# Mamba selective-scan block with SwiGLU feed-forward and post-layer norms

A Trainium2 kernel in raw Bass, and a series of changes to it. Each change is traced through the code, then its result is given.

The kernel works batch by batch, and each batch's scan has 32 groups: 2 halves times 4 chunks make 8 quads, each with 4 blocks. ACT computes a decay per group, GpSimd multiplies the inputs, DVE scans each group into `state` and weighs each quad with `c_ps`, and PE sums the weighted states in `y_ps`. Around these scans the dense jobs of the neighbouring batches (projections, convolution, feed-forward, norms) are placed at fixed steps of the ACT and DVE loops and in the rows of `PLAN` on PE, sharing three PSUM banks. Counting semaphores order the work: `decay_ready` and `scanned` for decays, `weighted_ready`, `c_ready` and `summed` for quads, `full` and `taken` for the dense banks.

## The inputs

The reference program's inputs, by name, type and shape:

~~~text
L0_attn_x: float32 [8, 512, 128]
L0_attn_norm_w: float32 [128]
L0_attn_in_proj_w: float32 [512, 128]
L0_attn_conv_w: float32 [256, 1, 4]
L0_attn_conv_b: float32 [256]
L0_attn_x_proj_w: float32 [96, 256]
L0_attn_dt_proj_w: float32 [256, 64]
L0_attn_dt_proj_b: float32 [256]
L0_attn_A_log: float32 [256, 16]
L0_attn_D: float32 [256]
L0_attn_out_proj_w: float32 [128, 256]
L0_ffn_w_gate: int32 [384, 128]
L0_ffn_w_up: int32 [384, 128]
L0_ffn_w_down: int32 [128, 384]
~~~

## The kernel

This version passes the check below. Parts that the changes do not touch are left out, as marked.

~~~python
import concourse.bass as bass
from concourse import mybir
from contextlib import ExitStack
def mamba_swiglu_postln(nc, x, norm_w, in_w, conv_w, conv_b, xp_w, dt_w, dt_b, a_log, d_skip, out_w,
                        gate_w, up_w, down_w, out):
    f32, f32r, i32 = mybir.dt.float32, mybir.dt.float32r, mybir.dt.int32
    ALU, ACT, AX = mybir.AluOpType, mybir.ActivationFunctionType, mybir.AxisListType
    P = 128
    B, T, M = x.shape
    TILES = T // P
    DI = out_w.shape[1]
    HALVES = DI // P
    NS = a_log.shape[1]
    R = dt_w.shape[1]
    TAPS = conv_w.shape[2]
    NL = 4
    DB = P // NL
    BLOCKS = P // DB
    CHUNKS = NS // NL
    QUADS = HALVES * CHUNKS
    GROUPS = BLOCKS * QUADS
    HID = gate_w.shape[0] // P
    XB = R + NS
    XC = XB + NS
    WSCALE = 1.0 / 127.0
    SILU2 = WSCALE * WSCALE * WSCALE / 2
    EPS = 1e-5
    DECAYS = 4
    ctx = ExitStack()
    with ctx:
        def sb(name, shape, dt=f32):
            return ctx.enter_context(nc.sbuf_tensor(name, shape, dt))
        def pair(name, shape, dt=f32):
            return [sb(f"{name}{i}", shape, dt) for i in range(2)]
        def pb(name):
            return ctx.enter_context(nc.psum_tensor(name, [P, T], f32))
        def sem(name):
            return ctx.enter_context(nc.semaphore(name))
# ... lines 39 to 57 left out
        gather = sb("gather", [P, DB])
        spread = sb("spread", [P, BLOCKS, P])
        powm = sb("powm", [P, B * TILES])
        x_all = sb("x_all", [P, B * TILES, M])
# ... lines 62 to 66 left out
        z_abs, z_pos, z_e, z_wm, z_ln = [sb(f"z_{n}", [P, HALVES, T]) for n in ("abs", "pos", "e", "wm", "ln")]
        z_w, delta, du = z_abs, z_ln, z_wm
        xd = pair("xd", [XC, T])
        u = pair("u_", [P, HALVES, T])
        sres = pair("sres", [P, HALVES, T])
        delta_rep = sb("delta_rep", [P, HALVES, BLOCKS, T])
        du_rep = sb("du_rep", [P, HALVES, BLOCKS, T])
        b_rep = pair("b_rep", [P, CHUNKS, T])
        y_out = pair("y_out", [P, TILES, M])
        prod_all = sb("prod", [P, 2, BLOCKS, T])
        prod = [prod_all[:, i, :, :] for i in range(2)]
        state = sb("state", [P, BLOCKS, T])
        weighted = pair("weighted", [P, BLOCKS, T])
        x_sq = prod_all[:, :, :, :].rearrange("p a c f -> p (a c f)")
        def room(buf):
            flat, at = buf.rearrange("p c t -> p (c t)"), [0]
            def cut(rows, cols, dt=f32):
                at[0] += cols
                assert at[0] <= BLOCKS * T
                return flat[0:rows, at[0] - cols:at[0]].bitcast(dt)
            return cut
        cut = room(state[:, :, :])
        in_raw = cut(P, 2 * HALVES * M).rearrange("p (c m) -> p c m", m=M)
        xp_raw, dt_raw = cut(XC, DI), cut(P, HALVES * R).rearrange("p (h r) -> p h r", r=R)
        al_raw, out_raw = cut(HALVES * BLOCKS, DB * NS), cut(M, DI)
        al_q = sb("al_q", [HALVES * BLOCKS, CHUNKS, P])
        cut = room(weighted[0][:, :, :])
        gate_raw, up_raw = [cut(P, HID * M, i32).rearrange("p (b m) -> p b m", m=M) for _ in range(2)]
        down_raw = cut(M, HID * P, i32)
        cut = room(weighted[1][:, :, :])
        gate_f, up_f = [cut(P, HID * M).rearrange("p (b m) -> p b m", m=M) for _ in range(2)]
        down_f = cut(M, HID * P)
        cut = room(delta_rep[:, 0, :, :])
        in_tap = cut(P, HALVES * TAPS * M).rearrange("p (h j m) -> p h j m", h=HALVES, j=TAPS)
        g = sb("g", [P, HALVES, T])
        r1 = sb("r1", [P, TILES, M])
# ... lines 103 to 109 left out
        x1_t = sb("x1_t", [M, T])
        g_th = sb("g_th", [P, 2, T])
        g_act = sb("g_act", [P, HID, T])
        st2 = sb("st2", [P, TILES, 6])
        mv2 = sb("mv2", [P, TILES, 2])
        ve2 = sb("ve2", [P, TILES])
        nm2 = sb("nm2", [P, TILES])
        nmr2 = sb("nmr2", [P, TILES])
        rs2 = sb("rs2", [P, TILES])
        decay_ps = [pb(f"decay_ps{i}") for i in range(DECAYS - 1)]
        decay = decay_ps + [sb("decay_sb", [P, T])]
        c_ps = pb("c_ps")
        y_ps = pb("y_ps")
        dense_ps = [pb(f"dense_ps{i}") for i in range(3)]
        ld_x0 = sem("ld_x0")
        ld_x = sem("ld_x")
        ld_in = sem("ld_in")
        ld_xp = sem("ld_xp")
        ld_cw = sem("ld_cw")
        ld_nw = sem("ld_nw")
# ... lines 130 to 187 left out
        PLAN = [["C", "S", "h", "xs0", "proj"],
# ... lines 189 to 195 left out
        BANK = {"h": 0, "xs0": 1, "proj": 2, "xs1": 0, "res0": 2, "res1": 1, "xd": 0, "z0": 2, "z1": 1, "x1": 0,
                "gate0": 1, "up0": 2, "gate1": 0, "up1": 1, "gate2": 2, "up2": 0, "b0": 1, "b1": 2,
                "down": 0, "b2": 1, "b3": 2}
        ALL_JOBS = [name for quad in PLAN for name in quad if name in BANK]
        OUT_JOBS = [n for n in ALL_JOBS if n in ("proj", "x1", "down") or n[:-1] in ("gate", "up")]
        IN_JOBS = [n for n in ALL_JOBS if n not in OUT_JOBS]
        HEAD_JOBS = ["h", "xs0", "xs1", "res0", "xd", "res1", "z0", "z1", "b1", "b0", "b2", "b3"]
        def jobs_of(k):
            return HEAD_JOBS if k < 0 else IN_JOBS if k < 1 else OUT_JOBS if k > B - 2 else ALL_JOBS
        class Iteration:
            def __init__(self, k0, ahead=0):
                self.k0, self.ahead = k0, ahead
                self.scan = 0 <= k0 < B
                self.ins = k0 < B - 1
                self.outs = k0 > 0
                self.now, self.next = k0 % 2, (k0 + 1) % 2
                self.names = jobs_of(k0)
                earlier = [n for k in range(-1, k0) for n in jobs_of(k)]
                self.before = [sum(BANK[n] == b for n in earlier) for b in range(3)]
            def count(self, each, batch, n):
                return each * (self.k0 + batch) + n + each * self.ahead
            def wait(self, eng, s, each, batch, n):
                if each * (self.k0 + batch) + n > 0:
                    eng.wait_ge(s, self.count(each, batch, n))
            def job_count(self, name, less=0):
                mine = [n for n in self.names if BANK[n] == BANK[name]]
                at = self.before[BANK[name]] + mine.index(name) + 1 - less
                return at, at + sum(b == BANK[name] for b in BANK.values()) * self.ahead
            def wait_full(self, eng, name):
                eng.wait_ge(full[BANK[name]], self.job_count(name)[1])
            def wait_taken(self, eng, name):
                eng.wait_ge(taken[BANK[name]], self.job_count(name)[1])
            def wait_free(self, eng, name):
                at, value = self.job_count(name, 1)
                if at > 0:
                    eng.wait_ge(taken[BANK[name]], value)
            def ps(self, name):
                return dense_ps[BANK[name]]
            def take(self, ins, name):
                ins.then_inc(taken[BANK[name]], 1)
        def run(eng, iteration):
            for k in (-1, 0):
                iteration(Iteration(k))
            with eng.Fori(0, (B - 2) // 2) as i:
                for k in (1, 2):
                    iteration(Iteration(k, 2 * i))
            for k in (B - 1, B):
                iteration(Iteration(k))
        block = ctx.enter_context(nc.Block())
        @block.sync
        def _(sp):
# ... lines 247 to 257 left out
            def replicate(dst, src, h, c, landed):
                rows = src[c * DB:(c + 1) * DB, h, :].unsqueeze(1).broadcast_to([DB, NL, T])
                sp.dma_start(dst[:, h, c, :], rows).then_inc(landed[h][c], 16)
            def iteration(it):
                def value(v):
                    return v if isinstance(v, int) else sp.snap(v)
# ... lines 264 to 284 left out
                if it.outs:
                    rows = y_rows[row:row + T, :] if isinstance(row, int) else y_rows[bass.ds(row, T), :]
                    sp.wait_ge(taken[BANK["down"]], done)
                    sp.dma_start(rows.rearrange("(i t) m -> t i m", t=P), y_out[it.next][:, :, :]
# ... lines 289 to 293 left out
        def _(pe):
            mm, turn = pe.matmul, pe.transpose
            pe.wait_ge(ident_ready, 1)
            for h in range(HALVES):
# ... lines 298 to 301 left out
            def early_weights():
                for h in range(HALVES):
                    last = turn(decay_ps[2][:, h * P:(h + 1) * P], in_raw[:, HALVES + h, :], ident[:, :])
                last.then_inc(wt_turned, 1)
                pe.wait_ge(ld_xp, 32)
                for h in range(HALVES):
                    turn(c_ps[:, h * P:h * P + XC], xp_raw[:, h * P:(h + 1) * P], ident[0:XC, 0:XC])
                    last = turn(c_ps[0:R, (2 + h) * P:(3 + h) * P], dt_raw[:, h, :], ident[:, :])
                last.then_inc(wt_turned, 1)
            def late_weights():
# ... lines 312 to 320 left out
                pe.wait_ge(wt_taken, 4)
                for ps, w in ((decay_ps[1], lambda b: down_f[:, b * P:(b + 1) * P]),
                              (decay_ps[2], lambda b: up_f[:, b, :]), (c_ps, lambda b: gate_f[:, b, :])):
                    for b in range(HID):
                        last = turn(ps[:, b * P:(b + 1) * P], w(b), ident[:, :])
                    last.then_inc(wt_turned, 1)
            def spread_delta(n):
                if n in (1, 2):
                    pe.wait_ge(wt_taken, 4 + n)
                if n == 3:
                    pe.wait_ge(scanned, 1)
                mm(decay_ps[n % 3][:, :], spread[:, n, :], delta[:, 0, :], start=True, stop=True
                   ).then_inc(delta_spread, 1)
            def spread_c(it, quad):
                it.wait(pe, weighted_ready, QUADS, 0, quad)
                mm(c_ps[:, :], pick[:, CHUNKS + quad % CHUNKS, :], xd[it.now][:, :], start=True, stop=True
                   ).then_inc(c_ready, 1)
            def sum_states(it, quad, batch=0):
                h, q = quad // CHUNKS, quad % CHUNKS
                it.wait(pe, weighted_ready, QUADS, batch, quad + 1)
                if q == 0:
                    it.wait(pe, g_ready, HALVES, batch, h)
                    side = it.now if batch == 0 else it.next
                    mm(y_ps[:, :], skip_t[:, h, :], u[side][:, h, :], start=True, stop=False)
                for c in range(BLOCKS):
                    last = mm(y_ps[DB * c:DB * c + DB, :], gather[:, :], weighted[quad % 2][:, c, :],
                              start=False, stop=(q == CHUNKS - 1), tile_position=(0, DB * c))
                last.then_inc(summed, 1)
            def job(it, name):
                ps, kind, n = it.ps(name), name, 0
                if name != "x1" and name[-1].isdigit():
                    kind, n = name[:-1], int(name[-1])
                it.wait_free(pe, name)
                if kind == "h":
                    it.wait(pe, hx_ready, 1, 1, 1)
                    for i in range(TILES):
                        last = turn(ps[:, i * P:(i + 1) * P], hx[:, i, :], ident[:, :])
                elif kind == "xs":
                    if n == 0:
                        it.wait_taken(pe, "h")
                        if it.k0 == -1:
                            pe.wait_ge(pad_ready, 1)
                    for j in range(TAPS):
                        last = mm(ps[:, :], tap_t[:, n, j, :], h_t[:, j:j + T], start=(j == 0), stop=(j == TAPS - 1))
                elif kind == "res":
                    last = mm(ps[:, :], res_t[:, n, :], h_t[:, TAPS - 1:], start=True, stop=True)
                elif kind == "xd":
                    it.wait_taken(pe, "xs0")
                    it.wait_taken(pe, "xs1")
                    for h in range(HALVES):
                        last = mm(ps[0:XC, :], xb_t[:, h, :], u[it.next][:, h, :],
                                  start=(h == 0), stop=(h == HALVES - 1))
                elif kind == "z":
                    it.wait_taken(pe, "xd")
                    last = mm(ps[:, :], dt_t[:, n, :], xd[it.next][0:R, :], start=True, stop=True)
                elif kind == "b":
                    last = mm(ps[:, :], pick[:, n, :], xd[it.next][:, :], start=True, stop=True)
                elif kind == "proj":
                    it.wait(pe, g_ready, HALVES, -1, HALVES)
                    for i in range(TILES):
                        for h in range(HALVES):
                            mm(ps[:, i * P:(i + 1) * P], g[:, h, i * P:(i + 1) * P], out_t[:, h, :],
                               start=(h == 0), stop=False)
                        at = (it.k0 - 1 + it.ahead) * TILES + i
                        xk = x_all[:, at, :] if isinstance(at, int) else x_all[:, bass.ds(at, 1), :]
                        last = mm(ps[:, i * P:(i + 1) * P], twice[:, :], xk, start=False, stop=True)
                elif kind == "x1":
                    it.wait(pe, x1_ready, 1, -1, 1)
                    for i in range(TILES):
                        last = turn(ps[:, i * P:(i + 1) * P], x1[:, i, :], ident[:, :])
                elif kind in ("gate", "up"):
                    if name == "gate0":
                        it.wait_taken(pe, "x1")
                    last = mm(ps[:, :], (gate_t if kind == "gate" else up_t)[:, n, :], x1_t[:, :], start=True, stop=True)
                elif kind == "down":
                    it.wait_taken(pe, f"up{HID - 1}")
                    for i in range(TILES):
                        for b in range(HID):
                            mm(ps[:, i * P:(i + 1) * P], g_act[:, b, i * P:(i + 1) * P], down_t[:, b, :],
                               start=(b == 0), stop=False)
                        last = mm(ps[:, i * P:(i + 1) * P], ident[:, :], x1[:, i, :], start=False, stop=True)
                last.then_inc(full[BANK[name]], 1)
            def iteration(it):
                if it.k0 == -1:
                    for name in it.names:
# ... lines 406 to 415 left out
                        if name == "b0":
                            pe.wait_ge(spread_made, 1)
                            pe.wait_ge(delta_ready, 1)
                            spread_delta(0)
                        job(it, name)
                        if name == "b0":
                            spread_delta(1)
                            spread_delta(2)
                    return
                if it.k0 == 0:
                    spread_delta(3)
                    pe.wait_ge(skip_ready, 1)
                    pe.wait_ge(wt_taken, 6)
                    pe.wait_ge(late_taken, 2)
                for quad, names in enumerate(PLAN):
                    for name in names:
                        if name == "C":
                            if it.scan:
                                spread_c(it, quad)
                        elif name == "S":
                            if quad > 0 and it.scan:
                                sum_states(it, quad - 1)
                            if quad == 0 and it.outs:
                                sum_states(it, QUADS - 1, -1)
                        elif name in it.names:
                            job(it, name)
            run(pe, iteration)
        @block.scalar
        def _(act):
            A = act.activation
# ... lines 446 to 451 left out
            act.dma_start(al_raw[:, :], a_log.rearrange("(b d) n -> b (d n)", d=DB)).then_inc(ld_out, 16)
            act.dma_start(out_raw[:, :], out_w).then_inc(ld_out, 16)
            act.wait_ge(ld_cw, 16)
            A(a_exp[:, 0:1], cw[:, 0, 0:1], ACT.Silu)
            def exp_decay(it, n):
                h, q, c = n // (CHUNKS * BLOCKS), n // BLOCKS % CHUNKS, n % BLOCKS
                spread_first = it.k0 == 0 and n < BLOCKS
                if spread_first:
                    act.wait_ge(delta_spread, n + 1)
                if it.k0 == 0 and n == BLOCKS:
                    act.wait_ge(decay_ready, BLOCKS)
                if q == (1 if it.k0 == 0 and h == 0 else 0):
                    it.wait(act, delta_in[h][c], 16, 0, 16)
                last = n - DECAYS if n >= DECAYS else (GROUPS - 1 - n) // DECAYS * DECAYS + n - GROUPS
                it.wait(act, scanned, GROUPS, 0, last + 1)
                col = (q * HALVES + h) * BLOCKS + c
                A(decay[n % DECAYS][:, :], decay_ps[n % 3][:, :] if spread_first else delta_rep[:, h, c, :],
                  ACT.Exp, scale=a_neg[:, col:col + 1]).then_inc(decay_ready, 1)
            def shift_scale(it, mv, mv_ready, ve, nm, ve_ready):
                it.wait(act, mv_ready, 1, -1, 1)
                A(ve[:, :], mv[:, :, 1], ACT.Copy, bias=EPS)
                A(nm[:, :], mv[:, :, 0], ACT.Copy, scale=-1.0).then_inc(ve_ready, 1)
            def normalise(it, dst, r, rs, nmr, shift_ready):
                it.wait(act, shift_ready, 1, -1, 1)
                for i in range(TILES):
                    last = A(dst[:, i, :], r(i), ACT.Identity, scale=rs[:, i:i + 1], bias=nmr[:, i:i + 1])
                return last
            def scale_x(it):
                for i in range(TILES):
                    at = (it.k0 + 1 + it.ahead) * TILES + i
                    xk = x_all[:, at, :] if isinstance(at, int) else x_all[:, bass.ds(at, 1), :]
                    rk = x_rs[:, at:at + 1] if isinstance(at, int) else x_rs[:, bass.ds(at, 1)]
                    last = A(hx[:, i, :], xk, ACT.Copy, scale=rk)
                last.then_inc(hx_ready, 1)
            def silu(it, name, dst, h):
                it.wait_full(act, f"{name}{h}")
                it.take(A(dst[it.next][:, h, :], it.ps(f"{name}{h}")[:, :], ACT.Silu,
                          bias=cb[:, h:h + 1] if name == "xs" else 0.0), f"{name}{h}")
            def z_parts(it, h):
                name = f"z{h}"
                it.wait_full(act, name)
                A(z_abs[:, h, :], it.ps(name)[:, :], ACT.Abs, bias=dtb[:, h:h + 1]).then_inc(z_step, 1)
                it.take(A(z_pos[:, h, :], it.ps(name)[:, :], ACT.Relu, bias=dtb[:, h:h + 1]), name)
            def take_b(it, q):
                it.wait_full(act, f"b{q}")
                it.take(A(b_rep[it.next][:, q, :], it.ps(f"b{q}")[:, :], ACT.Copy), f"b{q}")
            def dense(it, step):
                if it.ins:
                    if step == 0:
                        if it.k0 == 0:
                            act.wait_ge(rs_ready, 2)
                        scale_x(it)
                    if step == 2:
                        it.wait_full(act, "h")
                        it.take(A(h_t[:, TAPS - 1:], it.ps("h")[:, :], ACT.Copy, scale=nw[:, 0:1]), "h")
                    if step == 10:
                        it.wait(act, g_ready, HALVES, -1, HALVES)
                        for name, dst in (("xs", u), ("res", sres)):
                            for h in range(HALVES):
                                silu(it, name, dst, h)
                    if step == 13:
                        it.wait_full(act, "xd")
                        it.take(A(xd[it.next][:, :], it.ps("xd")[0:XC, :], ACT.Copy), "xd")
                    if step in (15, 16):
                        if step == 15:
                            it.wait(act, delta_ready, HALVES, 0, HALVES)
                        z_parts(it, step - 15)
                    if step == 17:
                        it.wait(act, z_step, 4, 1, 2)
                        A(z_e[:, :, :], z_abs[:, :, :], ACT.Exp, scale=-1.0
                          ).then_inc(z_step, 1)
                    if step == 18:
                        it.wait(act, z_step, 4, 1, 3)
                        A(z_w[:, :, :], z_e[:, :, :], ACT.Copy, bias=1.0).then_inc(z_step, 1)
                    if step == 19:
                        it.wait(act, prod_ready, QUADS, 0, CHUNKS + 1)
                        it.wait(act, z_step, 4, 1, 4)
                        A(z_wm[:, :, :], z_w[:, :, :], ACT.Copy, bias=-1.0).then_inc(wm_ready, 1)
                    if step == 22:
                        it.wait(act, z_step, 4, 1, 3)
                        A(z_ln[:, :, :], z_e[:, :, :], ACT.Ln, bias=1.0).then_inc(ln_ready, 1)
                    for q, at in enumerate((23, 24, 27, 28)):
                        if step == at:
                            take_b(it, q)
                if it.outs:
                    if step == 6:
                        it.wait_full(act, "proj")
                        it.take(A(r1[:, :, :], it.ps("proj")[:, :].rearrange("p (i m) -> p i m", m=M), ACT.Copy), "proj")
                    if step == 9:
                        shift_scale(it, mv1, mv1_ready, ve1, nm1, ve1_ready)
                    if step == 12:
                        normalise(it, x1, lambda i: r1[:, i, :], rs1, nmr1, shift1_ready).then_inc(x1_ready, 1)
                    if step == 16:
                        it.wait_full(act, "x1")
                        it.take(A(x1_t[:, :], it.ps("x1")[:, :], ACT.Copy), "x1")
                    for b, at in enumerate((18, 19, 21)):
                        if step == at:
                            it.wait_full(act, f"gate{b}")
                            A(g_th[:, b % 2, :], it.ps(f"gate{b}")[:, :], ACT.Tanh, scale=WSCALE / 2
                              ).then_inc(g_th_ready, 1)
                    if step == 29:
                        shift_scale(it, mv2, mv2_ready, ve2, nm2, ve2_ready)
                    if step == 31:
                        act.wait_ge(y_free[it.next], 16 + 16 * ((it.k0 - 1) // 2) + 8 * it.ahead)
                        ps = it.ps("down")
# ... lines 557 to 582 left out
            def late_copies():
                act.wait_ge(wt_turned, 8)
                A(gate_t[:, :, :].rearrange("p b h -> p (b h)"), c_ps[:, 0:HID * P], ACT.Copy).then_inc(late_taken, 1)
                A(out_t[:, :, :].rearrange("p h m -> p (h m)"), y_ps[:, P:(1 + HALVES) * P], ACT.Copy
                  ).then_inc(late_taken, 1)
                for q in (2, 3):
                    take_b(Iteration(-1), q)
            def iteration(it):
                if it.k0 == -1:
                    head(it)
                    return
                if it.scan:
                    exp_decay(it, 0)
                for n in range(GROUPS):
                    if it.scan and n + 1 < GROUPS:
                        exp_decay(it, n + 1)
                    if it.k0 == 0 and n == 1:
                        late_copies()
                    dense(it, n)
            run(act, iteration)
        @block.gpsimd
        def _(pool):
            TT = pool.tensor_tensor
# ... lines 606 to 620 left out
            pool.wait_ge(ms_ready, 1)
            TT(x_rs[:, 0:TILES], x_ms[:, 0:TILES], powm[:, 0:TILES], ALU.pow).then_inc(rs_ready, 1)
            pool.memset(spread[:, :, :], 0.0).then_inc(spread_set, 1)
            pool.wait_ge(spread_set, 1)
            sel(out=spread[:], in_=spread[:], compare_op=ALU.not_equal, fill=1.0, base=0,
                pattern=[[-DB, BLOCKS], [-1, DB], [0, NL]], channel_multiplier=1).then_inc(spread_made, 1)
            def late_setup():
                pool.wait_ge(ld_ffn, 48)
                pool.tensor_copy(gate_f[:], gate_raw[:]).then_inc(ffn_float, 1)
                pool.tensor_copy(up_f[:], up_raw[:]).then_inc(ffn_float, 1)
                pool.tensor_copy(down_f[:], down_raw[:]).then_inc(ffn_float, 1)
                pool.wait_ge(ms_ready, 2)
                TT(x_rs[:, TILES:], x_ms[:, TILES:], powm[:, TILES:], ALU.pow).then_inc(rs_ready, 1)
            def multiply(it, quad):
                h, q = quad // CHUNKS, quad % CHUNKS
                it.wait(pool, scanned, GROUPS, 0, BLOCKS * (quad - 1))
                if q == 0:
                    for c in range(BLOCKS):
                        it.wait(pool, du_in[h][c], 16, 0, 16)
                if quad == 0:
                    prev = Iteration(it.k0 - 1, it.ahead)
                    prev.wait_taken(pool, "b2")
                    prev.wait_taken(pool, "b3")
                b = b_rep[it.now][:, q, :].unsqueeze(1).broadcast_to([P, BLOCKS, T])
                TT(prod[quad % 2][:, :, :], du_rep[:, h, :, :], b, ALU.mult).then_inc(prod_ready, 1)
            def error(it, h):
                it.wait(pool, wm_ready, 1, 1, 1)
                TT(z_wm[:, h, :], z_e[:, h, :], z_wm[:, h, :], ALU.subtract).then_inc(soft_step, 1)
            def soften(it, h):
                it.wait(pool, ln_ready, 1, 1, 1)
                TT(z_ln[:, h, :], z_ln[:, h, :], z_pos[:, h, :], ALU.add).then_inc(soft_step, 1)
                it.wait(pool, soft_step, 4, 1, 3 + h)
                TT(delta[:, h, :], z_ln[:, h, :], z_wm[:, h, :], ALU.add).then_inc(delta_ready, 1)
            def scale_u(it, h):
                it.wait(pool, delta_ready, HALVES, 1, h + 1)
                if h == HALVES - 1:
                    it.wait(pool, decay_ready, GROUPS, 0, GROUPS)
                TT(du[:, h, :], delta[:, h, :], u[it.next][:, h, :], ALU.mult).then_inc(du_ready, 1)
            def scale_shift(it, ve, nm, ve_ready, rs, nmr, rs_ready_, shift_ready):
                it.wait(pool, ve_ready, 1, -1, 1)
                TT(rs[:, :], ve[:, :], powm[:, 0:TILES], ALU.pow).then_inc(rs_ready_, 1)
                it.wait(pool, rs_ready_, 1, -1, 1)
                TT(nmr[:, :], nm[:, :], rs[:, :], ALU.mult).then_inc(shift_ready, 1)
            def iteration(it):
                if it.k0 == -1:
# ... lines 666 to 668 left out
                    for c in (2, 3):
                        pool.wait_ge(du_in[0][c], 16)
                        TT(prod[0][:, c, :], du_rep[:, 0, c, :], b_rep[0][:, 0, :], ALU.mult
                           ).then_inc(third_ready if c == 2 else prod_ready, 1)
                    return
                for quad in range(1, QUADS):
# ... lines 675 to 702 left out
        def _(dve):
            TT, TS, STT = dve.tensor_tensor, dve.tensor_scalar, dve.scalar_tensor_tensor
            def mean_square(n, lo, hi):
                flat = x_all[:, lo:hi, :].rearrange("p t m -> p (t m)")
                TT(x_sq[:, lo * M:hi * M], flat, flat, ALU.mult).then_inc(ms_step, 1)
                dve.wait_ge(ms_step, 2 * n - 1)
                dve.tensor_reduce(out=x_ss[:, lo:hi], in_=x_sq[:, lo * M:hi * M].rearrange("p (t m) -> p t m", m=M),
                                  op=ALU.add, axis=AX.X).then_inc(ms_step, 1)
                dve.wait_ge(ms_step, 2 * n)
                TS(x_ms[:, lo:hi], x_ss[:, lo:hi], 1.0 / M, EPS, ALU.mult, ALU.add).then_inc(ms_ready, 1)
# ... lines 713 to 732 left out
            def late_setup():
                dve.wait_ge(ld_vec, 16 * 3)
                dve.wait_ge(ident_ready, 1)
                for h in range(HALVES):
                    last = TS(skip_t[:, h, :], ident[:, :], dsk[:, h:h + 1], None, ALU.mult)
                TS(twice[:, :], ident[:, :], 2.0, None, ALU.mult).then_inc(skip_ready, 1)
                dve.wait_ge(ld_out, 32)
                dve.tensor_copy(al_q[:, :, :].rearrange("b q (d n) -> b q d n", n=NL),
                                al_raw[:, :].rearrange("b (d q n) -> b q d n", q=CHUNKS, n=NL)).then_inc(al_sorted, 1)
                dve.wait_ge(ld_x, 16)
                mean_square(2, TILES, B * TILES)
            def relu_z(it, h):
                dve.wait_ge(z_step, 2 * h + 1)
                it.wait_full(dve, f"z{h}")
                it.take(TS(z_pos[:, h, :], it.ps(f"z{h}")[:, :], dtb[:, h:h + 1], 0.0, ALU.add, ALU.max), f"z{h}")
            def take_b(it, q):
                it.wait_full(dve, f"b{q}")
                it.take(dve.tensor_copy(b_rep[0][:, q, :], it.ps(f"b{q}")[:, :]), f"b{q}")
            def soften_first(it):
                relu_z(it, 0)
                dve.wait_ge(z_step, 2)
                TS(z_wm[:, 0, :], z_e[:, 0, :], 1.0, -1.0, ALU.add, ALU.add).then_inc(soft_step, 1)
                dve.wait_ge(soft_step, 1)
                TT(z_wm[:, 0, :], z_e[:, 0, :], z_wm[:, 0, :], ALU.subtract).then_inc(soft_step, 1)
                dve.wait_ge(ln0_ready, 1)
                it.wait_taken(dve, "z0")
                TT(z_ln[:, 0, :], z_ln[:, 0, :], z_pos[:, 0, :], ALU.add).then_inc(head_step, 1)
                dve.wait_ge(head_step, 1)
                TT(delta[:, 0, :], z_ln[:, 0, :], z_wm[:, 0, :], ALU.add).then_inc(delta_ready, 1)
                dve.wait_ge(delta_ready, 1)
                TT(du[:, 0, :], delta[:, 0, :], u[0][:, 0, :], ALU.mult).then_inc(du_ready, 1)
                relu_z(it, 1)
                dve.wait_ge(a_exped, 1)
                TS(a_neg[:, :], a_exp[:, :], -1.0, None, ALU.mult).then_inc(a_ready, 1)
                dve.wait_ge(wt_turned, 6)
                TS(down_t[:, :, :].rearrange("p b h -> p (b h)"), decay_ps[1][:, 0:HID * P], SILU2, None, ALU.mult
                   ).then_inc(wt_taken, 1)
                dve.wait_ge(wt_turned, 7)
                dve.tensor_copy(up_t[:, :, :].rearrange("p b h -> p (b h)"), decay_ps[2][:, 0:HID * P]
                                ).then_inc(wt_taken, 1)
                dve.wait_ge(z_step, 4)
                TS(z_wm[:, 1, :], z_e[:, 1, :], 1.0, -1.0, ALU.add, ALU.add).then_inc(wm_ready, 1)
                take_b(it, 0)
                take_b(it, 1)
            def multiply_first(it, c):
                if c == 0:
                    it.wait_taken(dve, "b0")
                dve.wait_ge(du_in[0][c], 16)
                TT(prod[0][:, c, :], du_rep[:, 0, c, :], b_rep[0][:, 0, :], ALU.mult).then_inc(first_ready, 1)
                dve.wait_ge(first_ready, c + 1)
            def scan(it, n):
                it.wait(dve, weighted_ready, QUADS, 0, n // BLOCKS)
                it.wait(dve, decay_ready, GROUPS, 0, n + 1)
                if it.k0 == 0 and n < 2:
                    multiply_first(Iteration(-1), n)
                elif it.k0 == 0 and n == 2:
                    dve.wait_ge(third_ready, 1)
                elif n % BLOCKS == 0 or it.k0 == 0 and n == 3:
                    it.wait(dve, prod_ready, QUADS, 0, n // BLOCKS + 1)
                dve.tensor_tensor_scan(state[:, n % BLOCKS, :], decay[n % DECAYS][:, :],
                                       prod[n // BLOCKS % 2][:, n % BLOCKS, :], 0.0,
                                       ALU.mult, ALU.add).then_inc(scanned, 1)
            def weigh(it, quad):
                it.wait(dve, scanned, GROUPS, 0, BLOCKS * (quad + 1))
                it.wait(dve, summed, QUADS, 0, quad - 1)
                it.wait(dve, c_ready, QUADS, 0, quad + 1)
                TT(weighted[quad % 2][:, :, :], state[:, :, :],
                   c_ps[:, :].unsqueeze(1).broadcast_to([P, BLOCKS, T]), ALU.mult).then_inc(weighted_ready, 1)
            def combine(it, h, batch):
                side = it.now if batch == 0 else it.next
                it.wait(dve, summed, QUADS, batch, CHUNKS * (h + 1))
                TT(g[:, h, :], y_ps[:, :], sres[side][:, h, :], ALU.mult).then_inc(g_ready, 1)
            def dense(it, step):
                if it.outs:
                    if step == 2:
                        combine(it, 1, -1)
                    if step == 7:
                        it.wait_taken(dve, "proj")
                        for i in range(TILES):
                            last = dve.bn_stats(st1[:, i, :], r1[:, i, :])
                        last.then_inc(ln1_step, 1)
                    if step == 8:
                        for i in range(TILES):
                            last = dve.bn_aggr(mv1[:, i, :], st1[:, i, :])
                        last.then_inc(mv1_ready, 1)
                if it.scan and step == 18:
                    combine(it, 0, 0)
                if it.outs:
                    for b, (at, then) in enumerate(((19, 20), (20, 21), (22, 23))):
                        if step == then:
                            it.wait_full(dve, f"up{b}")
                            it.wait_taken(dve, f"gate{b}")
                            it.take(TT(g_act[:, b, :], g_act[:, b, :], it.ps(f"up{b}")[:, :], ALU.mult), f"up{b}")
                    for b, (at, then) in enumerate(((19, 20), (20, 21), (22, 23))):
                        if step == at:
                            it.wait(dve, g_th_ready, HID, -1, b + 1)
                            it.take(STT(out=g_act[:, b, :], in0=g_th[:, b % 2, :], scalar=1.0,
                                        in1=it.ps(f"gate{b}")[:, :], op0=ALU.add, op1=ALU.mult), f"gate{b}")
                    if step == 27:
                        it.wait_full(dve, "down")
                        for i in range(TILES):
                            last = dve.bn_stats(st2[:, i, :], it.ps("down")[:, i * P:(i + 1) * P])
                        last.then_inc(ln2_step, 1)
                    if step == 28:
                        for i in range(TILES):
                            last = dve.bn_aggr(mv2[:, i, :], st2[:, i, :])
                        last.then_inc(mv2_ready, 1)
            def iteration(it):
                if it.k0 == -1:
                    late_setup()
                    soften_first(it)
                    return
                for n in range(GROUPS):
                    if it.outs and n in (8, 28):
                        it.wait(dve, ln1_step if n == 8 else ln2_step, 1, -1, 1)
                    if it.scan:
                        scan(it, n)
                        if n % BLOCKS == BLOCKS - 1:
                            weigh(it, n // BLOCKS)
                    dense(it, n)
            run(dve, iteration)
_NAMES = ["x", "norm_w", "in_proj_w", "conv_w", "conv_b", "x_proj_w", "dt_proj_w", "dt_proj_b", "A_log", "D",
          "out_proj_w"]
_INS = ["L0_attn_" + n for n in _NAMES] + ["L0_ffn_w_gate", "L0_ffn_w_up", "L0_ffn_w_down"]
def kernel(**inputs):
    import numpy as np
    import concourse.bacc as bacc
    from concourse.bass_utils import run_bass_kernel_spmd
    nc = bacc.Bacc("TRN2", target_bir_lowering=False, num_devices=1)
    arrays, args = {}, []
    for name in _INS:
        a = np.ascontiguousarray(inputs[name])
        arrays[name + "_in"] = a
        args.append(nc.dram_tensor(name + "_in", a.shape, mybir.dt.from_np(a.dtype), kind="ExternalInput").ap())
    shape = np.shape(inputs["L0_attn_x"])
    out = nc.dram_tensor("out_dram", shape, mybir.dt.float32, kind="ExternalOutput").ap()
# ... lines 869 to 872 left out
~~~

## The check

Each version is built for the chip and then run in the instruction-level simulator with its race detector on. The run must end, and the outputs must be finite and agree with the reference within bounds. A version can fail by a data race (a PSUM bank conflict among them), a semaphore race, a deadlock, NaN or inf, wrong values, a read of memory that it has not written, or a refusal by the build. The simulator fills memory that was never written with NaN and refuses most reads of bytes that still belong to an earlier tile.

## Change 1, to the kernel above

~~~diff
--- before.py
+++ after.py
@@ -25,7 +25,7 @@
     WSCALE = 1.0 / 127.0
     SILU2 = WSCALE * WSCALE * WSCALE / 2
     EPS = 1e-5
-    DECAYS = 4
+    DECAYS = 3
     ctx = ExitStack()
     with ctx:
         def sb(name, shape, dt=f32):
@@ -116,8 +116,7 @@
         nm2 = sb("nm2", [P, TILES])
         nmr2 = sb("nmr2", [P, TILES])
         rs2 = sb("rs2", [P, TILES])
-        decay_ps = [pb(f"decay_ps{i}") for i in range(DECAYS - 1)]
-        decay = decay_ps + [sb("decay_sb", [P, T])]
+        decay_ps = [pb(f"decay_ps{i}") for i in range(DECAYS)]
         c_ps = pb("c_ps")
         y_ps = pb("y_ps")
         dense_ps = [pb(f"dense_ps{i}") for i in range(3)]
@@ -327,9 +326,9 @@
             def spread_delta(n):
                 if n in (1, 2):
                     pe.wait_ge(wt_taken, 4 + n)
-                if n == 3:
-                    pe.wait_ge(scanned, 1)
-                mm(decay_ps[n % 3][:, :], spread[:, n, :], delta[:, 0, :], start=True, stop=True
+                if n >= DECAYS:
+                    pe.wait_ge(scanned, n - DECAYS + 1)
+                mm(decay_ps[n % DECAYS][:, :], spread[:, n, :], delta[:, 0, :], start=True, stop=True
                    ).then_inc(delta_spread, 1)
             def spread_c(it, quad):
                 it.wait(pe, weighted_ready, QUADS, 0, quad)
@@ -423,7 +422,7 @@
                             spread_delta(2)
                     return
                 if it.k0 == 0:
-                    spread_delta(3)
+                    spread_delta(DECAYS)
                     pe.wait_ge(skip_ready, 1)
                     pe.wait_ge(wt_taken, 6)
                     pe.wait_ge(late_taken, 2)
@@ -458,14 +457,12 @@
                 spread_first = it.k0 == 0 and n < BLOCKS
                 if spread_first:
                     act.wait_ge(delta_spread, n + 1)
-                if it.k0 == 0 and n == BLOCKS:
-                    act.wait_ge(decay_ready, BLOCKS)
                 if q == (1 if it.k0 == 0 and h == 0 else 0):
                     it.wait(act, delta_in[h][c], 16, 0, 16)
                 last = n - DECAYS if n >= DECAYS else (GROUPS - 1 - n) // DECAYS * DECAYS + n - GROUPS
                 it.wait(act, scanned, GROUPS, 0, last + 1)
                 col = (q * HALVES + h) * BLOCKS + c
-                A(decay[n % DECAYS][:, :], decay_ps[n % 3][:, :] if spread_first else delta_rep[:, h, c, :],
+                A(decay_ps[n % DECAYS][:, :], decay_ps[n % DECAYS][:, :] if spread_first else delta_rep[:, h, c, :],
                   ACT.Exp, scale=a_neg[:, col:col + 1]).then_inc(decay_ready, 1)
             def shift_scale(it, mv, mv_ready, ve, nm, ve_ready):
                 it.wait(act, mv_ready, 1, -1, 1)
@@ -789,7 +786,7 @@
                     dve.wait_ge(third_ready, 1)
                 elif n % BLOCKS == 0 or it.k0 == 0 and n == 3:
                     it.wait(dve, prod_ready, QUADS, 0, n // BLOCKS + 1)
-                dve.tensor_tensor_scan(state[:, n % BLOCKS, :], decay[n % DECAYS][:, :],
+                dve.tensor_tensor_scan(state[:, n % BLOCKS, :], decay_ps[n % DECAYS][:, :],
                                        prod[n // BLOCKS % 2][:, n % BLOCKS, :], 0.0,
                                        ALU.mult, ALU.add).then_inc(scanned, 1)
             def weigh(it, quad):
~~~

The change cuts the decay buffers from four to three, all in PSUM, with `exp_decay` writing in place over the spread delta for the first groups, and drops the ACT wait on `decay_ready` at group `BLOCKS`. Two things are to be checked: whether each `decay_ps` bank is rewritten only after its previous scan, across batches too, and whether `exp_decay` can drop that wait with no unordered access to a bank.

`exp_decay` writes its bank after `it.wait(act, scanned, GROUPS, 0, last + 1)`, with `GROUPS` at 32. For n >= 3, `last` is n - 3, the previous group in that bank. For n = 0, 1, 2 the other arm gives -2, -1, -3: groups 30, 31, 29 of the batch before, which lie in banks 0, 1, 2. PE's one write to an already scanned bank, `spread_delta(DECAYS)`, writes bank 0 after `scanned` reaches 1, the scan of group 0. Every rewrite follows the scan that read the bank.

Group 3 now reads and writes `decay_ps[0]` in one activation, after `delta_spread` reaches 4. Group `BLOCKS`, 4, writes `decay_ps[1]`, last touched by activation 1 and scan 1. It waits for `scanned` at 2, and scan 1 had waited for `decay_ready` at 2, so both are complete. Bank 0 is next written by group 6, which waits for `scanned` at 4, and scan 3 had waited for `decay_ready` at 4. The deleted wait has no access left to order.

Verdict: it passes the check.

Result: the version passed the check.

## Change 2, to the kernel above

~~~diff
--- before.py
+++ after.py
@@ -458,8 +458,6 @@
                 spread_first = it.k0 == 0 and n < BLOCKS
                 if spread_first:
                     act.wait_ge(delta_spread, n + 1)
-                if it.k0 == 0 and n == BLOCKS:
-                    act.wait_ge(decay_ready, BLOCKS)
                 if q == (1 if it.k0 == 0 and h == 0 else 0):
                     it.wait(act, delta_in[h][c], 16, 0, 16)
                 last = n - DECAYS if n >= DECAYS else (GROUPS - 1 - n) // DECAYS * DECAYS + n - GROUPS
~~~

The change deletes the wait in `exp_decay` that holds group `BLOCKS` of the first batch until `decay_ready` reaches `BLOCKS`. Two things are to be checked: whether the read of `decay_ps[0]` by group 3 is ordered before the write of `decay_ps[0]` by group 4, and whether the write of `decay_ps[0]` by `spread_delta(3)` is ordered before that same write.

`decay` holds the three banks and then `decay_sb`, and `DECAYS` is 4. Group 3 therefore reads `decay_ps[n % 3]`, bank 0, and writes `decay_sb`, while group 4 writes `decay[4 % 4]`, bank 0 again. Group 4 has `last` equal to 0, so it waits for `scanned` at 1. Scan 0 had waited for `decay_ready` at 1, which proves activation 0 complete and says nothing of activation 3. The `delta_in` count comes from a DMA, and the wait for `h` in `dense(it, 2)` comes from PE's transposes of `hx`; neither depends on activation 3. The Trainium skill's ScalarE page says that back-to-back activations overlap, so issue order does not show that the read has finished.

PE's write in `spread_delta(3)` raises `delta_spread` to 4. Group 3 waits for that count, and group 4 follows it on ACT's in-order queue, so this write is ordered.

The read of `decay_ps[0]` by group 3 and its write by group 4 have no semaphore between them, which is a data race.

Verdict: it fails with a data race.

Result: the version failed with a data race.

~~~text
RaceCondition: Single-core race (core 0)
WRITE(decay_ps0) without proper synchronization with prior op READ(decay_ps0) which is Activation instruction #38, but this WRITE is only synchronized with Activation instructions through #35.
Prior Instruction I-1069 : ACT Activation wait:S[delta_spread]>=4 out=[dt.float32@decay_sb_set:[[512, 128], [1, 512]]] in=[dt.float32@decay_ps0_set:[[512, 128], [1, 512]], 0, dt.float32@a_neg_set+3:[[32, 128], [1, 1]], 0] func=ActivationFunctionType.Exp  update:S[decay_ready]++1
Current Instruction I-1074 : ACT Activation wait:S[scanned]>=1 out=[dt.float32@decay_ps0_set:[[512, 128], [1, 512]]] in=[dt.float32@delta_rep_set:[[4096, 128], [1, 512]], 0, dt.float32@a_neg_set+8:[[32, 128], [1, 1]], 0] func=ActivationFunctionType.Exp  update:S[decay_ready]++1
~~~

## Change 3, on top of change 1

~~~diff
--- before.py
+++ after.py
@@ -75,7 +75,7 @@
         y_out = pair("y_out", [P, TILES, M])
         prod_all = sb("prod", [P, 2, BLOCKS, T])
         prod = [prod_all[:, i, :, :] for i in range(2)]
-        state = sb("state", [P, BLOCKS, T])
+        state = pair("state", [P, BLOCKS, T])
         weighted = pair("weighted", [P, BLOCKS, T])
         x_sq = prod_all[:, :, :, :].rearrange("p a c f -> p (a c f)")
         def room(buf):
@@ -85,7 +85,7 @@
                 assert at[0] <= BLOCKS * T
                 return flat[0:rows, at[0] - cols:at[0]].bitcast(dt)
             return cut
-        cut = room(state[:, :, :])
+        cut = room(state[0][:, :, :])
         in_raw = cut(P, 2 * HALVES * M).rearrange("p (c m) -> p c m", m=M)
         xp_raw, dt_raw = cut(XC, DI), cut(P, HALVES * R).rearrange("p (h r) -> p h r", r=R)
         al_raw, out_raw = cut(HALVES * BLOCKS, DB * NS), cut(M, DI)
@@ -531,17 +531,17 @@
                         if step == at:
                             take_b(it, q)
                 if it.outs:
-                    if step == 6:
+                    if step == 8:
                         it.wait_full(act, "proj")
                         it.take(A(r1[:, :, :], it.ps("proj")[:, :].rearrange("p (i m) -> p i m", m=M), ACT.Copy), "proj")
-                    if step == 9:
+                    if step == 11:
                         shift_scale(it, mv1, mv1_ready, ve1, nm1, ve1_ready)
-                    if step == 12:
+                    if step == 13:
                         normalise(it, x1, lambda i: r1[:, i, :], rs1, nmr1, shift1_ready).then_inc(x1_ready, 1)
                     if step == 16:
                         it.wait_full(act, "x1")
                         it.take(A(x1_t[:, :], it.ps("x1")[:, :], ACT.Copy), "x1")
-                    for b, at in enumerate((18, 19, 21)):
+                    for b, at in enumerate((19, 20, 21)):
                         if step == at:
                             it.wait_full(act, f"gate{b}")
                             A(g_th[:, b % 2, :], it.ps(f"gate{b}")[:, :], ACT.Tanh, scale=WSCALE / 2
@@ -778,7 +778,8 @@
                 TT(prod[0][:, c, :], du_rep[:, 0, c, :], b_rep[0][:, 0, :], ALU.mult).then_inc(first_ready, 1)
                 dve.wait_ge(first_ready, c + 1)
             def scan(it, n):
-                it.wait(dve, weighted_ready, QUADS, 0, n // BLOCKS)
+                if n % BLOCKS == 0:
+                    it.wait(dve, weighted_ready, QUADS, 0, n // BLOCKS - 1)
                 it.wait(dve, decay_ready, GROUPS, 0, n + 1)
                 if it.k0 == 0 and n < 2:
                     multiply_first(Iteration(-1), n)
@@ -786,14 +787,14 @@
                     dve.wait_ge(third_ready, 1)
                 elif n % BLOCKS == 0 or it.k0 == 0 and n == 3:
                     it.wait(dve, prod_ready, QUADS, 0, n // BLOCKS + 1)
-                dve.tensor_tensor_scan(state[:, n % BLOCKS, :], decay_ps[n % DECAYS][:, :],
+                dve.tensor_tensor_scan(state[n // BLOCKS % 2][:, n % BLOCKS, :], decay_ps[n % DECAYS][:, :],
                                        prod[n // BLOCKS % 2][:, n % BLOCKS, :], 0.0,
                                        ALU.mult, ALU.add).then_inc(scanned, 1)
-            def weigh(it, quad):
-                it.wait(dve, scanned, GROUPS, 0, BLOCKS * (quad + 1))
-                it.wait(dve, summed, QUADS, 0, quad - 1)
-                it.wait(dve, c_ready, QUADS, 0, quad + 1)
-                TT(weighted[quad % 2][:, :, :], state[:, :, :],
+            def weigh(it, quad, batch=0):
+                it.wait(dve, scanned, GROUPS, batch, BLOCKS * (quad + 1))
+                it.wait(dve, summed, QUADS, batch, quad - 1)
+                it.wait(dve, c_ready, QUADS, batch, quad + 1)
+                TT(weighted[quad % 2][:, :, :], state[quad % 2][:, :, :],
                    c_ps[:, :].unsqueeze(1).broadcast_to([P, BLOCKS, T]), ALU.mult).then_inc(weighted_ready, 1)
             def combine(it, h, batch):
                 side = it.now if batch == 0 else it.next
@@ -801,26 +802,26 @@
                 TT(g[:, h, :], y_ps[:, :], sres[side][:, h, :], ALU.mult).then_inc(g_ready, 1)
             def dense(it, step):
                 if it.outs:
-                    if step == 2:
+                    if step == 3:
                         combine(it, 1, -1)
-                    if step == 7:
+                    if step == 8:
                         it.wait_taken(dve, "proj")
                         for i in range(TILES):
                             last = dve.bn_stats(st1[:, i, :], r1[:, i, :])
                         last.then_inc(ln1_step, 1)
-                    if step == 8:
+                    if step == 9:
                         for i in range(TILES):
                             last = dve.bn_aggr(mv1[:, i, :], st1[:, i, :])
                         last.then_inc(mv1_ready, 1)
-                if it.scan and step == 18:
+                if it.scan and step == 19:
                     combine(it, 0, 0)
                 if it.outs:
-                    for b, (at, then) in enumerate(((19, 20), (20, 21), (22, 23))):
+                    for b, (at, then) in enumerate(((20, 21), (21, 22), (23, 24))):
                         if step == then:
                             it.wait_full(dve, f"up{b}")
                             it.wait_taken(dve, f"gate{b}")
                             it.take(TT(g_act[:, b, :], g_act[:, b, :], it.ps(f"up{b}")[:, :], ALU.mult), f"up{b}")
-                    for b, (at, then) in enumerate(((19, 20), (20, 21), (22, 23))):
+                    for b, (at, then) in enumerate(((20, 21), (21, 22), (23, 24))):
                         if step == at:
                             it.wait(dve, g_th_ready, HID, -1, b + 1)
                             it.take(STT(out=g_act[:, b, :], in0=g_th[:, b % 2, :], scalar=1.0,
@@ -840,13 +841,15 @@
                     soften_first(it)
                     return
                 for n in range(GROUPS):
-                    if it.outs and n in (8, 28):
-                        it.wait(dve, ln1_step if n == 8 else ln2_step, 1, -1, 1)
                     if it.scan:
                         scan(it, n)
-                        if n % BLOCKS == BLOCKS - 1:
-                            weigh(it, n // BLOCKS)
+                        if n % BLOCKS == 0 and n > 0:
+                            weigh(it, n // BLOCKS - 1)
+                        elif n == 0 and it.outs:
+                            weigh(it, QUADS - 1, -1)
                     dense(it, n)
+                if it.k0 == B - 1:
+                    weigh(it, QUADS - 1)
             run(dve, iteration)
 _NAMES = ["x", "norm_w", "in_proj_w", "conv_w", "conv_b", "x_proj_w", "dt_proj_w", "dt_proj_b", "A_log", "D",
           "out_proj_w"]
~~~

The change doubles `state`, issues each `weigh` after the next quad's first scan, moves several dense steps, and removes the DVE waits on `ln1_step` and `ln2_step`. Two things are to be checked: whether the `bn_stats` results in `st1` and `st2` are complete before `bn_aggr` reads them, and whether the jobs that `silu` awaits at step 10 depend only on decays already issued by then.

`bn_stats` writes `st1` at DVE step 8 and `bn_aggr` reads it at step 9. The increment of `ln1_step` remains, but no line waits for it. In between, `scan(it, 9)` waits for decay 9, whose activation had waited for `scanned` at 7. The furthest DVE count awaited is 8, by `weigh` of quad 1 at n = 8, and scan 7 raises it before these `bn_stats` are issued. No semaphore orders the read of `st1` after its writes.

`st2` has the same fault: `weigh` of quad 6 at n = 28 awaits scan 27, issued before step 27's `bn_stats`. `st1` is met first. The Trainium skill's VectorE page reports that one intervening operation removed the stale reads it measured, and others stand between here, so it is the check's rule that is broken.

ACT enters `dense(it, 10)` with decays issued through 11, and its `g_ready` wait needs only `combine(it, 1, -1)` at step 3. DVE's step 9 needs ACT's step 8 and decay 9, both earlier, so in an iteration with `outs` the race on `st1` does not depend on what `silu` awaits at step 10.

Verdict: it fails with a data race.

Result: the version failed with a data race.

~~~text
RaceCondition: Single-core race (core 0)
READ(st1) without proper synchronization with prior op WRITE(st1) which is DVE instruction #93, but this READ is only synchronized with DVE instructions through #90.
Prior Instruction I-2479 : DVE BNStats wait:S[taken2]>=R[DVE_tmp_2476] out=[dt.float32@st1_set:[[24, 128], [1, 6]]] in=[dt.float32@r1_set:[[512, 128], [1, 128]]] 
Current Instruction I-2487 : DVE BNStatsAggregate out=[dt.float32@mv1_set:[[8, 128], [1, 2]]] in=[dt.float32@st1_set:[[24, 128], [1, 6]]] 
~~~

## Change 4, on top of change 1

~~~diff
--- before.py
+++ after.py
@@ -75,7 +75,7 @@
         y_out = pair("y_out", [P, TILES, M])
         prod_all = sb("prod", [P, 2, BLOCKS, T])
         prod = [prod_all[:, i, :, :] for i in range(2)]
-        state = sb("state", [P, BLOCKS, T])
+        state = pair("state", [P, BLOCKS, T])
         weighted = pair("weighted", [P, BLOCKS, T])
         x_sq = prod_all[:, :, :, :].rearrange("p a c f -> p (a c f)")
         def room(buf):
@@ -85,7 +85,7 @@
                 assert at[0] <= BLOCKS * T
                 return flat[0:rows, at[0] - cols:at[0]].bitcast(dt)
             return cut
-        cut = room(state[:, :, :])
+        cut = room(state[0][:, :, :])
         in_raw = cut(P, 2 * HALVES * M).rearrange("p (c m) -> p c m", m=M)
         xp_raw, dt_raw = cut(XC, DI), cut(P, HALVES * R).rearrange("p (h r) -> p h r", r=R)
         al_raw, out_raw = cut(HALVES * BLOCKS, DB * NS), cut(M, DI)
@@ -501,12 +501,12 @@
                     if step == 2:
                         it.wait_full(act, "h")
                         it.take(A(h_t[:, TAPS - 1:], it.ps("h")[:, :], ACT.Copy, scale=nw[:, 0:1]), "h")
-                    if step == 10:
+                    if step == 11:
                         it.wait(act, g_ready, HALVES, -1, HALVES)
                         for name, dst in (("xs", u), ("res", sres)):
                             for h in range(HALVES):
                                 silu(it, name, dst, h)
-                    if step == 13:
+                    if step == 14:
                         it.wait_full(act, "xd")
                         it.take(A(xd[it.next][:, :], it.ps("xd")[0:XC, :], ACT.Copy), "xd")
                     if step in (15, 16):
@@ -524,10 +524,10 @@
                         it.wait(act, prod_ready, QUADS, 0, CHUNKS + 1)
                         it.wait(act, z_step, 4, 1, 4)
                         A(z_wm[:, :, :], z_w[:, :, :], ACT.Copy, bias=-1.0).then_inc(wm_ready, 1)
-                    if step == 22:
+                    if step == 23:
                         it.wait(act, z_step, 4, 1, 3)
                         A(z_ln[:, :, :], z_e[:, :, :], ACT.Ln, bias=1.0).then_inc(ln_ready, 1)
-                    for q, at in enumerate((23, 24, 27, 28)):
+                    for q, at in enumerate((24, 25, 27, 28)):
                         if step == at:
                             take_b(it, q)
                 if it.outs:
@@ -778,7 +778,8 @@
                 TT(prod[0][:, c, :], du_rep[:, 0, c, :], b_rep[0][:, 0, :], ALU.mult).then_inc(first_ready, 1)
                 dve.wait_ge(first_ready, c + 1)
             def scan(it, n):
-                it.wait(dve, weighted_ready, QUADS, 0, n // BLOCKS)
+                if n % BLOCKS == 0:
+                    it.wait(dve, weighted_ready, QUADS, 0, n // BLOCKS - 1)
                 it.wait(dve, decay_ready, GROUPS, 0, n + 1)
                 if it.k0 == 0 and n < 2:
                     multiply_first(Iteration(-1), n)
@@ -786,14 +787,14 @@
                     dve.wait_ge(third_ready, 1)
                 elif n % BLOCKS == 0 or it.k0 == 0 and n == 3:
                     it.wait(dve, prod_ready, QUADS, 0, n // BLOCKS + 1)
-                dve.tensor_tensor_scan(state[:, n % BLOCKS, :], decay_ps[n % DECAYS][:, :],
+                dve.tensor_tensor_scan(state[n // BLOCKS % 2][:, n % BLOCKS, :], decay_ps[n % DECAYS][:, :],
                                        prod[n // BLOCKS % 2][:, n % BLOCKS, :], 0.0,
                                        ALU.mult, ALU.add).then_inc(scanned, 1)
-            def weigh(it, quad):
-                it.wait(dve, scanned, GROUPS, 0, BLOCKS * (quad + 1))
-                it.wait(dve, summed, QUADS, 0, quad - 1)
-                it.wait(dve, c_ready, QUADS, 0, quad + 1)
-                TT(weighted[quad % 2][:, :, :], state[:, :, :],
+            def weigh(it, quad, batch=0):
+                it.wait(dve, scanned, GROUPS, batch, BLOCKS * (quad + 1))
+                it.wait(dve, summed, QUADS, batch, quad - 1)
+                it.wait(dve, c_ready, QUADS, batch, quad + 1)
+                TT(weighted[quad % 2][:, :, :], state[quad % 2][:, :, :],
                    c_ps[:, :].unsqueeze(1).broadcast_to([P, BLOCKS, T]), ALU.mult).then_inc(weighted_ready, 1)
             def combine(it, h, batch):
                 side = it.now if batch == 0 else it.next
@@ -801,7 +802,7 @@
                 TT(g[:, h, :], y_ps[:, :], sres[side][:, h, :], ALU.mult).then_inc(g_ready, 1)
             def dense(it, step):
                 if it.outs:
-                    if step == 2:
+                    if step == 3:
                         combine(it, 1, -1)
                     if step == 7:
                         it.wait_taken(dve, "proj")
@@ -812,10 +813,10 @@
                         for i in range(TILES):
                             last = dve.bn_aggr(mv1[:, i, :], st1[:, i, :])
                         last.then_inc(mv1_ready, 1)
-                if it.scan and step == 18:
+                if it.scan and step == 19:
                     combine(it, 0, 0)
                 if it.outs:
-                    for b, (at, then) in enumerate(((19, 20), (20, 21), (22, 23))):
+                    for b, (at, then) in enumerate(((20, 21), (21, 22), (23, 24))):
                         if step == then:
                             it.wait_full(dve, f"up{b}")
                             it.wait_taken(dve, f"gate{b}")
~~~

The change doubles `state`, relaxes the `weighted_ready` wait in `scan`, gives `weigh` a batch argument, and moves several ACT and DVE dense steps later, leaving `weigh` at each quad's last group. Two things are to be checked: whether `scan` rewrites a half of `state` only after the `weigh` that reads it, and whether `gate2` can still fill `dense_ps[2]` with `up0` taken at step 21.

`scan` writes `state[n // BLOCKS % 2]`, so quad q reuses the half of quad q - 2. Its first group waits for `weighted_ready` at 8k + q - 1 in batch k, the increment of that quad's `weigh`. For q = 0 this is 8k - 1, quad 6 of the batch before; for q = 1 it is 8k, quad 7. The quad's other three scans follow the wait on DVE. `weigh` reads `state[quad % 2]` after `scanned` counts all four scans of its quad. No half is rewritten early.

`BANK` puts `up0` and `gate2` in bank 2. ACT awaits `gate2` at step 21 with decays issued through 22, because `exp_decay(it, n + 1)` precedes `dense(it, n)`. DVE takes `up0` at step 21, for which it must pass scan 21, so decay 21 is enough. That take also awaits `gate0`, whose `STT` stays at step 19 and needs ACT's tanh of step 18. `combine(it, 0, 0)` at step 19 needs scan 19. Bank 2 is freed while ACT stands at step 21.

Verdict: it passes the check.

Result: the version passed the check.
